# On-device check that the edges arrive sorted by destination, with a conditional counting sort into node blocks, ahead of the GNN edge-table setup

A Trainium2 kernel in raw Bass, reviewed for correctness before it was run.

## The reference

~~~python
import numpy as np
import jax
import jax.numpy as jnp
def _softmax(x, axis=-1):
    return jax.nn.softmax(x, axis=axis)
def _gelu(x):
    return jax.nn.gelu(x, approximate=True)
def _silu(x):
    return jax.nn.silu(x)
def _sigmoid(x):
    return jax.nn.sigmoid(x)
def _layernorm(x, axis=-1, eps=1e-05):
    m = jnp.mean(x, axis=axis, keepdims=True)
    v = jnp.var(x, axis=axis, keepdims=True)
    return (x - m) / jnp.sqrt(v + eps)
def _scatter_add(tgt, idx, src, axis=0):
    return tgt.at[idx].add(src)
def _segment_sum(src, seg, n):
    return jax.ops.segment_sum(src, seg, n)
kernel_name = 'mk_gnn_preln_d1_gnn_r8_7851a4'
def setup_inputs(seed: int=0):
    np.random.seed(seed)
    _w = jnp.asarray
    def _rec_inputs():
        import jax
        import jax.numpy as jnp
        _gk = jax.random.key(seed)
        x = -0.000202 + 1 * jax.random.normal(jax.random.fold_in(_gk, 1), (12500, 128), jnp.float32)
        src = jax.random.randint(jax.random.fold_in(_gk, 2), (200000,), 0, 12500, jnp.int32)
        dst = jnp.minimum((12500 * jax.random.uniform(jax.random.fold_in(_gk, 3), (200000,)) ** 2.0).astype(jnp.int32), 99999)
        _o = jnp.argsort(dst, stable=True)
        src = src[_o]
        dst = dst[_o]
        return (x, src, dst)
    x, src, dst = _rec_inputs()
    def _L0_gnn_setup():
        import jax, jax.numpy as jnp
        import numpy as np
        N, E = (6250, 100000)
        IN_C, HID, OUT_C = (128, 256, 128)
        EPS = 1e-05
        def _sage_conv(x, src, dst, Wl, bl, Wr):
            agg = jax.ops.segment_sum(x[src], dst, num_segments=x.shape[0])
            deg = jax.ops.segment_sum(jnp.ones_like(dst, dtype=x.dtype), dst, num_segments=x.shape[0])
            mean = agg / jnp.maximum(deg, 1.0)[:, None]
            return mean @ Wl + bl + x @ Wr
        def _batchnorm(x, g, b):
            m = jnp.mean(x, axis=0)
            v = jnp.mean((x - m) ** 2, axis=0)
            return (x - m) * jax.lax.rsqrt(v + EPS) * g + b
        key = jax.random.key(seed)
        ks = jax.random.split(key, 16)
        x = jax.random.normal(ks[0], (N, IN_C), dtype=jnp.float32)
        edge_index = jax.random.randint(ks[1], (2, E), 0, N, dtype=jnp.int64)
        def lin(k, fan_in, fan_out):
            bound = 1.0 / np.sqrt(fan_in)
            return jax.random.uniform(k, (fan_in, fan_out), jnp.float32, -bound, bound)
        return {'x': x, 'edge_index': edge_index, 'Wl0': lin(ks[2], IN_C, HID), 'bl0': jnp.zeros((HID,), jnp.float32), 'Wr0': lin(ks[3], IN_C, HID), 'g0': jnp.ones((HID,), jnp.float32), 'b0': jnp.zeros((HID,), jnp.float32), 'Wl1': lin(ks[4], HID, HID), 'bl1': jnp.zeros((HID,), jnp.float32), 'Wr1': lin(ks[5], HID, HID), 'g1': jnp.ones((HID,), jnp.float32), 'b1': jnp.zeros((HID,), jnp.float32), 'Wl2': lin(ks[6], HID, OUT_C), 'bl2': jnp.zeros((OUT_C,), jnp.float32), 'Wr2': lin(ks[7], HID, OUT_C)}
    _L0_gnn_all = _L0_gnn_setup()
    _L0_gnn_in = {k: v for k, v in _L0_gnn_all.items() if k in ('Wl0', 'bl0', 'Wr0', 'g0', 'b0', 'Wl1', 'bl1', 'Wr1', 'g1', 'b1', 'Wl2', 'bl2', 'Wr2')}
    del _L0_gnn_all
    return {'x': x, 'src': src, 'dst': dst, 'L0_gnn_Wl0': _L0_gnn_in['Wl0'], 'L0_gnn_bl0': _L0_gnn_in['bl0'], 'L0_gnn_Wr0': _L0_gnn_in['Wr0'], 'L0_gnn_g0': _L0_gnn_in['g0'], 'L0_gnn_b0': _L0_gnn_in['b0'], 'L0_gnn_Wl1': _L0_gnn_in['Wl1'], 'L0_gnn_bl1': _L0_gnn_in['bl1'], 'L0_gnn_Wr1': _L0_gnn_in['Wr1'], 'L0_gnn_g1': _L0_gnn_in['g1'], 'L0_gnn_b1': _L0_gnn_in['b1'], 'L0_gnn_Wl2': _L0_gnn_in['Wl2'], 'L0_gnn_bl2': _L0_gnn_in['bl2'], 'L0_gnn_Wr2': _L0_gnn_in['Wr2']}
def reference(x, src, dst, L0_gnn_Wl0, L0_gnn_bl0, L0_gnn_Wr0, L0_gnn_g0, L0_gnn_b0, L0_gnn_Wl1, L0_gnn_bl1, L0_gnn_Wr1, L0_gnn_g1, L0_gnn_b1, L0_gnn_Wl2, L0_gnn_bl2, L0_gnn_Wr2):
    import jax
    import jax.numpy as jnp
    def _L0_gnn_ref(x, edge_index, Wl0, bl0, Wr0, g0, b0, Wl1, bl1, Wr1, g1, b1, Wl2, bl2, Wr2):
        import jax, jax.numpy as jnp
        import numpy as np
        N, E = (6250, 100000)
        IN_C, HID, OUT_C = (128, 256, 128)
        EPS = 1e-05
        def _sage_conv(x, src, dst, Wl, bl, Wr):
            agg = jax.ops.segment_sum(x[src], dst, num_segments=x.shape[0])
            deg = jax.ops.segment_sum(jnp.ones_like(dst, dtype=x.dtype), dst, num_segments=x.shape[0])
            mean = agg / jnp.maximum(deg, 1.0)[:, None]
            return mean @ Wl + bl + x @ Wr
        def _batchnorm(x, g, b):
            m = jnp.mean(x, axis=0)
            v = jnp.mean((x - m) ** 2, axis=0)
            return (x - m) * jax.lax.rsqrt(v + EPS) * g + b
        src, dst = (edge_index[0], edge_index[1])
        h = _sage_conv(x, src, dst, Wl0, bl0, Wr0)
        h = jax.nn.relu(_batchnorm(h, g0, b0))
        h = _sage_conv(h, src, dst, Wl1, bl1, Wr1)
        h = jax.nn.relu(_batchnorm(h, g1, b1))
        return _sage_conv(h, src, dst, Wl2, bl2, Wr2)
    edge_index = jnp.stack([src, dst])
    h = jnp.maximum(_layernorm(x, axis=-1), 0.0)
    x = x + _L0_gnn_ref(h, edge_index, L0_gnn_Wl0, L0_gnn_bl0, L0_gnn_Wr0, L0_gnn_g0, L0_gnn_b0, L0_gnn_Wl1, L0_gnn_bl1, L0_gnn_Wr1, L0_gnn_g1, L0_gnn_b1, L0_gnn_Wl2, L0_gnn_bl2, L0_gnn_Wr2)
    return x
_drawn_inputs = setup_inputs
def setup_inputs(seed=0):
    import zlib
    import numpy as np
    out = dict(_drawn_inputs(seed))
    spreads = {'L0_gnn_bl0': (0.0, 0.1),
     'L0_gnn_g0': (1.0, 0.2),
     'L0_gnn_b0': (0.0, 0.1),
     'L0_gnn_bl1': (0.0, 0.1),
     'L0_gnn_g1': (1.0, 0.2),
     'L0_gnn_b1': (0.0, 0.1),
     'L0_gnn_bl2': (0.0, 0.1)}
    factors = {}
    for name, (base, spread) in spreads.items():
        noise = np.random.default_rng([zlib.crc32(name.encode()), seed]).standard_normal(out[name].shape)
        drawn = base * np.exp(spread * noise) if base else spread * noise
        out[name] = jnp.asarray(drawn.astype(out[name].dtype))
    for name, factor in factors.items():
        out[name] = (out[name] * factor).astype(out[name].dtype)
    return out
~~~

## The kernel before

This version passed the check below.

~~~python
import concourse.bass as bass
from concourse import mybir
from contextlib import ExitStack
P = 128
NODES = 12500
EDGES = 200000
IN_C, HID, OUT_C = 128, 256, 128
EPS = 1e-5
BLOCKS = -(-NODES // P)
PADDED = BLOCKS * P
LAST_ROWS = NODES - (BLOCKS - 1) * P
TILES = -(-EDGES // P)
WALK = TILES + BLOCKS - 1
KCH = -(-WALK // P)
STEPS = KCH * P
HALF = 8
PER_IT = 2 * HALF
ITERS = STEPS // PER_IT
TAB_ROWS = STEPS
PAD_EDGES = TAB_ROWS * P - EDGES
NO_NODE = 1 << 20
CH = 2 * P
CHUNKS = PADDED // CH
LAST_COLS = NODES - (CHUNKS - 1) * CH
def gnn_kernel(nc, x, src, dst, Wl0, bl0, Wr0, g0, b0, Wl1, bl1, Wr1, g1, b1, Wl2, bl2, Wr2, out):
    f32 = mybir.dt.float32
    i32 = mybir.dt.int32
    u32 = mybir.dt.uint32
    ALU = mybir.AluOpType
    ACT = mybir.ActivationFunctionType
    ds = bass.ds
    ctx = ExitStack()
    with ctx:
        def sb(name, shape, dt=f32):
            return ctx.enter_context(nc.sbuf_tensor(name, shape, dt))
        def sem(name):
            return ctx.enter_context(nc.semaphore(name))
        def dram(name, shape, dt=f32):
            return nc.dram_tensor(name, shape, dt, kind="Internal").ap()
        src_tab = dram("src_tab", [TAB_ROWS, P], i32)
        dst_tab = dram("dst_tab", [TAB_ROWS, P], i32)
        block_dram = dram("block_dram", [STEPS], i32)
        table = [dram("table0", [PADDED, IN_C]), dram("table1", [PADDED, HID]), dram("table2", [PADDED, OUT_C])]
        big = sb("big", [P, 3, PADDED])
        ring = sb("ring", [P, PER_IT, HID])
        onehot = sb("onehot", [P, PER_IT, P])
        idx_all = sb("idx_all", [P, STEPS], i32)
        rel_all = sb("rel_all", [P, STEPS])
        block_row = sb("block_row", [1, STEPS], i32)
        idx_now = sb("idx_now", [P, 2, HALF], i32)
        w0 = sb("w0", [P, 2, HID])
        w1 = sb("w1", [P, 2, 2, HID])
        w2 = sb("w2", [P, 2, 2 * OUT_C])
        cols = sb("cols", [P, 6, 2])
        bl2_all = sb("bl2_all", [P, OUT_C])
        iota_row = sb("iota_row", [P, P])
        part_col = sb("part_col", [P, 1])
        ident = sb("ident", [P, P])
        ones = sb("ones", [P, P])
        zeros = sb("zeros", [P, 1, CH])
        block_end = sb("block_end", [P, BLOCKS - 1])
        block_no = sb("block_no", [P, BLOCKS - 1])
        step_no = sb("step_no", [P, KCH])
        pads = sb("pads", [P, 2, P], i32)
        firsts = sb("firsts", [P, KCH], i32)
        firsts_f = sb("firsts_f", [P, KCH])
        ends = sb("ends", [P, BLOCKS - 1])
        block_of = sb("block_of", [P, KCH])
        first_node = sb("first_node", [P, KCH])
        first_node_i = sb("first_node_i", [P, KCH], i32)
        tile_no = sb("tile_no", [P, KCH], i32)
        stats = sb("stats", [P, 2 * CHUNKS, 6])
        rstd = sb("rstd", [P, BLOCKS])
        bn_mv = sb("bn_mv", [P, 2, 2])
        bn_scale = sb("bn_scale", [P, 2])
        bn_shift = sb("bn_shift", [P, 2])
        bn_tmp = sb("bn_tmp", [P, 2])
        row_stage = ring[:, 0:4, :].rearrange("p (u j) c -> p u j c", u=2)
        h_stage = ring[:, 8:12, :].rearrange("p (u j) c -> p u j c", u=2)
        src_nat = big[:, 2, 0:STEPS].bitcast(i32)
        dst_nat = big[:, 2, STEPS:2 * STEPS].bitcast(i32)
        src_f = big[:, 2, 2 * STEPS:3 * STEPS]
        rel_f = big[:, 2, 3 * STEPS:4 * STEPS]
        starts_below = big[:, 2, 4 * STEPS:4 * STEPS + KCH * (BLOCKS - 1)].rearrange("p (c b) -> p c b", c=KCH)
        below = big[:, 2, 6 * STEPS:6 * STEPS + KCH * (BLOCKS - 1)].rearrange("p (c b) -> p c b", c=KCH)
        res = big[:, 0, :].rearrange("p (b f) -> p b f", f=OUT_C)
        scratch = 6 * STEPS + KCH * (BLOCKS - 1)
        mv = big[:, 2, scratch:scratch + 2 * BLOCKS].rearrange("p (b s) -> p b s", s=2)
        nbias = big[:, 2, scratch + 2 * BLOCKS:scratch + 3 * BLOCKS]
        x_nat = big[:, 1, :].rearrange("p (b f) -> p b f", f=IN_C)
        ps = ctx.enter_context(nc.psum_tensor("ps", [P, 8, 512], f32))
        s_const = sem("s_const")
        s_pads = sem("s_pads")
        s_weights = sem("s_weights")
        s_x = sem("s_x")
        s_tabs = sem("s_tabs")
        s_firsts = sem("s_firsts")
        s_cmp = sem("s_cmp")
        s_counts = sem("s_counts")
        s_ids = sem("s_ids")
        s_brow_out = sem("s_brow_out")
        s_brow = sem("s_brow")
        s_nat = sem("s_nat")
        s_natf = sem("s_natf")
        s_edgeT = sem("s_edgeT")
        s_edges = sem("s_edges")
        s_dve = sem("s_dve")
        s_lnst = sem("s_lnst")
        s_var = sem("s_var")
        s_sd = sem("s_sd")
        s_lncoef = sem("s_lncoef")
        s_h0 = sem("s_h0")
        s_h0T = sem("s_h0T")
        s_h0ev = sem("s_h0ev")
        s_h0_out = [sem(f"s_h0_out{u}") for u in range(2)]
        s_tables = sem("s_tables")
        s_zero = sem("s_zero")
        s_idx = sem("s_idx")
        s_half = sem("s_half")
        s_rows = [sem(f"s_rows{h}") for h in range(2)]
        s_hot = sem("s_hot")
        s_sum = sem("s_sum")
        s_acc = sem("s_acc")
        s_mean = sem("s_mean")
        s_inv = sem("s_inv")
        s_zmm = sem("s_zmm")
        s_z = sem("s_z")
        s_bnst = sem("s_bnst")
        s_bnvar = sem("s_bnvar")
        s_bnsd = sem("s_bnsd")
        s_bn = sem("s_bn")
        s_h = sem("s_h")
        s_rowmm = sem("s_rowmm")
        s_selfmm = sem("s_selfmm")
        s_rowev = sem("s_rowev")
        s_selfev = sem("s_selfev")
        s_row_out = [sem(f"s_row_out{u}") for u in range(2)]
        s_h2 = sem("s_h2")
        s_pmm = sem("s_pmm")
        s_pev = sem("s_pev")
        s_p_out = [sem(f"s_p_out{u}") for u in range(2)]
        s_x2 = [sem(f"s_x2{u}") for u in range(2)]
        s_x2b = sem("s_x2b")
        s_r2 = sem("s_r2")
        s_out = sem("s_out")
        EVEN, ODD = (CHUNKS + 1) // 2, CHUNKS // 2
        def each_chunk(eng, body, peeled=1):
            for t in range(peeled):
                body(2 * t, 0, t)
                body(2 * t + 1, 1, t)
            with eng.Fori(peeled, CHUNKS // 2) as t:
                for u in range(2):
                    body(t * 2 + u, u, t)
            body(CHUNKS - 1, 0, CHUNKS // 2)
        def wait(eng, s, value):
            if not isinstance(value, int) or value > 0:
                eng.wait_ge(s, value)
        def last_chunk(n):
            return isinstance(n, int) and n == CHUNKS - 1
        block = ctx.enter_context(nc.Block())
        @block.sync
        def _(sp):
            flat = [tab.rearrange("t e -> (t e)") for tab in (src_tab, dst_tab)]
            for tab, edges in zip(flat, (src, dst)):
                sp.dma_start(tab[0:EDGES].rearrange("(a n) -> a n", a=16),
                             edges.rearrange("(a n) -> a n", a=16)).then_inc(s_tabs, 16)
            full = PAD_EDGES // P
            left = PAD_EDGES - full * P
            sp.wait_ge(s_pads, 3)
            for k, tab in enumerate(flat):
                sp.dma_start(tab[EDGES:EDGES + full * P].rearrange("(a n) -> a n", n=P),
                             pads[0:full, k, :]).then_inc(s_tabs, 16)
                sp.dma_start(tab[EDGES + full * P:EDGES + full * P + left].rearrange("(a n) -> a n", a=1),
                             pads[0:1, k, 0:left]).then_inc(s_tabs, 16)
            xb = x[0:(BLOCKS - 1) * P, :].rearrange("(b p) f -> p b f", p=P)
            sp.dma_start(x_nat[:, 0:BLOCKS - 1, :], xb).then_inc(s_x, 16)
            sp.dma_start(x_nat[0:LAST_ROWS, BLOCKS - 1, :], x[(BLOCKS - 1) * P:NODES, :]).then_inc(s_x, 16)
            sp.wait_ge(s_tabs, 16 * 6)
            with nc.allow_non_contiguous_dma(reason="one word of each tile"):
                sp.dma_start(firsts[:, :], dst_tab[:, 0].rearrange("(c p) -> p c", p=P)).then_inc(s_firsts, 16)
            sp.wait_ge(s_ids, 1)
            with nc.allow_non_contiguous_dma(reason="one word a step"):
                sp.dma_start(block_dram.rearrange("(c p) -> p c", p=P), first_node_i[:, :]).then_inc(s_brow_out, 16)
            sp.wait_ge(s_brow_out, 16)
            sp.dma_start(block_row[0:1, :], block_dram.rearrange("(a n) -> a n", a=1)).then_inc(s_brow, 16)
            tb0 = table[0].rearrange("(b p) f -> p b f", p=P)
            def store_h0(n, u, t):
                sp.wait_ge(s_h0, (n + 1) * 2)
                sp.dma_start(tb0[:, ds(n * 2, 2), :],
                             h_stage[:, u].rearrange("p j c -> p (j c)")[:, 0:CH].rearrange("p (j f) -> p j f", j=2)
                             ).then_inc(s_h0_out[u], 16)
            each_chunk(sp, store_h0)
            sp.wait_ge(s_h0_out[0], 16 * EVEN)
            sp.wait_ge(s_h0_out[1], 16 * ODD)
            sp.sem_inc(s_tables, 1)
            tb1 = table[1].rearrange("(b p) f -> p b f", p=P)
            def store_1(n, u, t):
                sp.wait_ge(s_rowev, n + 1)
                sp.dma_start(tb1[:, ds(n * 2, 2), :], row_stage[:, u]).then_inc(s_row_out[u], 16)
            each_chunk(sp, store_1)
            sp.wait_ge(s_row_out[0], 16 * EVEN)
            sp.wait_ge(s_row_out[1], 16 * ODD)
            sp.sem_inc(s_tables, 1)
            sp.wait_ge(s_sum, 2 + 2 * 2 * ITERS)
            tb2 = table[2].rearrange("(b p) f -> p b f", p=P)
            def load_x_store_2(n, u, t):
                wait(sp, s_r2, n - 1)
                if last_chunk(n):
                    sp.dma_start(row_stage[:, u, 1, 0:P], x[n * CH:n * CH + P, :]).then_inc(s_x2[u], 16)
                    sp.dma_start(row_stage[0:LAST_ROWS, u, 1, P:2 * P], x[n * CH + P:NODES, :]).then_inc(s_x2[u], 16)
                else:
                    sp.dma_start(row_stage[:, u, 1, :].rearrange("p (j f) -> p j f", j=2),
                                 x[ds(n * CH, CH), :].rearrange("(j p) f -> p j f", p=P)).then_inc(s_x2[u], 16)
                sp.wait_ge(s_pev, n + 1)
                sp.dma_start(tb2[:, ds(n * 2, 2), :],
                             row_stage[:, u, 0, :].rearrange("p (j f) -> p j f", j=2)).then_inc(s_p_out[u], 16)
            each_chunk(sp, load_x_store_2)
            sp.wait_ge(s_p_out[0], 16 * EVEN)
            sp.wait_ge(s_p_out[1], 16 * ODD)
            sp.sem_inc(s_tables, 1)
            sp.wait_ge(s_acc, PER_IT + 3 * PER_IT * ITERS)
            body_rows = (BLOCKS - 1) * P
            sp.dma_start(out[0:body_rows, :].rearrange("(b p) f -> p b f", p=P),
                         res[:, 0:BLOCKS - 1, :]).then_inc(s_out, 16)
            sp.dma_start(out[body_rows:NODES, :], res[0:LAST_ROWS, BLOCKS - 1, :]).then_inc(s_out, 16)
            sp.wait_ge(s_out, 32)
        @block.gpsimd
        def _(pool):
            pool.memset(pads[:, 0, :], 0).then_inc(s_pads, 1)
            pool.memset(pads[:, 1, :], NO_NODE).then_inc(s_pads, 1)
            pool.memset(x_nat[:, BLOCKS - 1, :], 0.0).then_inc(s_pads, 1)
            f = dict(allow_small_or_imprecise_dtypes=True)
            pool.iota(iota_row[:, :], [[1, P]], base=0, channel_multiplier=0, **f).then_inc(s_const, 1)
            pool.iota(part_col[:, :], [[0, 1]], base=0, channel_multiplier=1, **f).then_inc(s_const, 1)
            pool.iota(block_end[:, :], [[P, BLOCKS - 1]], base=P, channel_multiplier=0, **f).then_inc(s_const, 1)
            pool.iota(block_no[:, :], [[1, BLOCKS - 1]], base=0, channel_multiplier=0, **f).then_inc(s_const, 1)
            pool.iota(step_no[:, :], [[P, KCH]], base=0, channel_multiplier=1, **f).then_inc(s_const, 1)
            pool.memset(ones[:, :], 1.0).then_inc(s_const, 1)
            pool.memset(zeros[:, :, :], 0.0).then_inc(s_const, 1)
            pool.wait_ge(s_ids, 1)
            for c in range(KCH):
                for tab, nat in ((src_tab, src_nat), (dst_tab, dst_nat)):
                    pool.indirect_dma_start(
                        out=nat[:, c * P:(c + 1) * P], out_offset=None, in_=tab[:, :],
                        in_offset=bass.IndirectOffsetOnAxis(ap=tile_no[:, c:c + 1].bitcast(u32), axis=0),
                    ).then_inc(s_nat, 16)
            for layer in range(3):
                width = table[layer].shape[1]
                pool.wait_ge(s_tables, layer + 1)
                with pool.Fori(0, ITERS) as i:
                    for h in range(2):
                        pool.wait_ge(s_idx, i * 2 + (2 * ITERS * layer + h + 1))
                        pool.sem_inc(s_half, 1)
                        for j in range(HALF):
                            pool.indirect_dma_start(
                                out=ring[:, h * HALF + j, 0:width], out_offset=None, in_=table[layer][:, :],
                                in_offset=bass.IndirectOffsetOnAxis(ap=idx_now[:, h, j:j + 1].bitcast(u32), axis=0),
                            ).then_inc(s_rows[h], 16)
        @block.scalar
        def _(act):
            for k, w in enumerate((Wl0, Wr0)):
                act.dma_start(w0[:, k, :], w).then_inc(s_weights, 16)
            for k, w in enumerate((Wl1, Wr1)):
                act.dma_start(w1[:, k], w.rearrange("(k p) n -> p k n", p=P)).then_inc(s_weights, 16)
            for k, w in enumerate((Wl2, Wr2)):
                act.dma_start(w2[:, :, k * OUT_C:(k + 1) * OUT_C],
                              w.rearrange("(k p) n -> p k n", p=P)).then_inc(s_weights, 16)
            with nc.allow_non_contiguous_dma(reason="vectors over the features"):
                for k, v in enumerate((bl0, g0, b0, bl1, g1, b1)):
                    act.dma_start(cols[:, k, :], v.rearrange("(m p) -> p m", p=P)).then_inc(s_weights, 16)
            act.dma_start(bl2_all[:, :], bl2.rearrange("(a n) -> a n", a=1).to_broadcast([P, OUT_C])).then_inc(s_weights, 16)
            act.wait_ge(s_var, 1)
            nc.scalar.activation(rstd[:, :], rstd[:, :], ACT.Sqrt).then_inc(s_sd, 1)
            act.wait_ge(s_lncoef, 1)
            def normalise(n, u, t):
                wait(act, s_h0T, n - 1)
                wait(act, s_h0_out[u], t * 16)
                for j in range(2):
                    b = n * 2 + j
                    nc.scalar.activation(h_stage[:, u, 0, j * P:(j + 1) * P],
                                         x_nat[:, ds(b, 1), :].rearrange("p a f -> p (a f)"), ACT.Relu,
                                         bias=nbias[:, ds(b, 1)], scale=rstd[:, ds(b, 1)]).then_inc(s_h0, 1)
            each_chunk(act, normalise)
            act.wait_ge(s_h0, BLOCKS)
            nc.scalar.activation(big[:, 1, :].rearrange("p (n c) -> p n c", c=CH),
                                 zeros[:, :, :].to_broadcast([P, CHUNKS, CH]), ACT.Copy).then_inc(s_zero, 1)
            def stage_indices(layer):
                with act.Fori(0, ITERS) as i:
                    for h in range(2):
                        act.wait_ge(s_sum, i * 2 + (2 * ITERS * layer + h + 1))
                        nc.scalar.activation(idx_now[:, h, :], idx_all[:, ds(i * PER_IT + h * HALF, HALF)],
                                             ACT.Copy).then_inc(s_idx, 1)
            act.wait_ge(s_edges, 2)
            act.wait_ge(s_weights, 16 * 13)
            act.wait_ge(s_h0T, CHUNKS)
            stage_indices(0)
            def evacuate_z(n, u, t):
                act.wait_ge(s_zmm, n + 1)
                for m in range(2):
                    nc.scalar.activation(big[:, m, ds(n * CH, CH)], ps[:, u, m * CH:(m + 1) * CH], ACT.Identity,
                                         bias=cols[:, 0, m:m + 1]).then_inc(s_z, 1)
            each_chunk(act, evacuate_z)
            def batch_norm_sd(layer):
                act.wait_ge(s_bnvar, layer + 1)
                nc.scalar.activation(bn_tmp[:, :], bn_tmp[:, :], ACT.Sqrt).then_inc(s_bnsd, 1)
                act.wait_ge(s_bn, layer + 1)
            def relu_chunk(n, u, staged):
                for m in range(2):
                    nc.scalar.activation(h_stage[:, u, m, :], big[:, m, ds(n * CH, CH)], ACT.Relu,
                                         bias=bn_shift[:, m:m + 1], scale=bn_scale[:, m:m + 1]).then_inc(staged, 1)
            def relu_1(n, u, t):
                wait(act, s_selfmm, n - 1)
                relu_chunk(n, u, s_h)
            batch_norm_sd(0)
            each_chunk(act, relu_1)
            act.wait_ge(s_selfmm, CHUNKS)
            stage_indices(1)
            def relu_2(n, u, t):
                wait(act, s_pmm, n - 1)
                relu_chunk(n, u, s_h2)
            batch_norm_sd(1)
            each_chunk(act, relu_2)
            act.wait_ge(s_pmm, CHUNKS)
            act.wait_ge(s_r2, CHUNKS)
            stage_indices(2)
        @block.tensor
        def _(pe):
            pe.sem_inc(s_sum, 2)
            pe.wait_ge(s_const, 7)
            pe.wait_ge(s_cmp, KCH)
            for c in range(KCH):
                last = nc.tensor.matmul(ps[:, 0, 0:BLOCKS - 1], ones[:, :], starts_below[:, c, :],
                                        start=(c == 0), stop=(c == KCH - 1))
            last.then_inc(s_counts, 1)
            pe.wait_ge(s_natf, KCH + 1)
            for k, nat in enumerate((src_f, rel_f)):
                for c in range(KCH):
                    last = nc.tensor.transpose(ps[:, 4 * k + c // 4, (c % 4) * P:(c % 4 + 1) * P],
                                               nat[:, c * P:(c + 1) * P], ident[:, :])
                last.then_inc(s_edgeT, 1)
            def transpose_h0(n, u, t):
                pe.wait_ge(s_h0, (n + 1) * 2)
                wait(pe, s_h0ev, n - 1)
                for j in range(2):
                    last = nc.tensor.transpose(ps[:, u, j * P:(j + 1) * P], h_stage[:, u, 0, j * P:(j + 1) * P],
                                               ident[:, :])
                last.then_inc(s_h0T, 1)
            pe.wait_ge(s_edges, 2)
            each_chunk(pe, transpose_h0)
            pe.wait_ge(s_h0ev, CHUNKS)
            def sum_edges(layer):
                with pe.Fori(0, ITERS) as i:
                    for h in range(2):
                        pe.wait_ge(s_hot, i * 2 + (2 * ITERS * layer + h + 1))
                        pe.wait_ge(s_rows[h], i * (16 * HALF) + 16 * HALF * (ITERS * layer + 1))
                        pe.wait_ge(s_acc, i * PER_IT + (PER_IT * ITERS * layer + HALF * (h + 1)))
                        for j in range(HALF):
                            k = h * HALF + j
                            step = ps[:, k // 2, (k % 2) * 256:(k % 2) * 256 + 256]
                            if layer == 2:
                                last = nc.tensor.matmul(step[:, 0:P], onehot[:, k, :], ring[:, k, 0:OUT_C],
                                                        start=True, stop=True)
                                continue
                            second = ones[:, :] if layer == 0 else ring[:, k, P:2 * P]
                            nc.tensor.matmul(step[:, 0:P], ring[:, k, 0:P], onehot[:, k, :], start=True, stop=True)
                            last = nc.tensor.matmul(step[:, P:2 * P], second, onehot[:, k, :], start=True, stop=True)
                        last.then_inc(s_sum, 1)
            sum_edges(0)
            pe.wait_ge(s_weights, 16 * 13)
            pe.wait_ge(s_acc, PER_IT + PER_IT * ITERS)
            def z_chunk(n, u, t):
                pe.wait_ge(s_mean, n + 1)
                wait(pe, s_z, (n - 1) * 2)
                for m in range(2):
                    zm = ps[:, u, m * CH:(m + 1) * CH]
                    nc.tensor.matmul(zm, w0[:, 0, m * P:(m + 1) * P], big[:, 1, ds(n * CH, CH)], start=True, stop=False)
                    last = nc.tensor.matmul(zm, w0[:, 1, m * P:(m + 1) * P], big[:, 0, ds(n * CH, CH)],
                                            start=False, stop=True)
                last.then_inc(s_zmm, 1)
            each_chunk(pe, z_chunk)
            pe.wait_ge(s_z, 2 * CHUNKS)
            def rows_and_self(n, u, t):
                pe.wait_ge(s_h, (n + 1) * 2)
                wait(pe, s_rowev, n - 1)
                for j in range(2):
                    for k in range(2):
                        last = nc.tensor.matmul(ps[:, u, j * HID:(j + 1) * HID], h_stage[:, u, k, j * P:(j + 1) * P],
                                                w1[:, 0, k, :], start=(k == 0), stop=(k == 1))
                last.then_inc(s_rowmm, 1)
                wait(pe, s_selfev, (n - 1) * 2)
                for m in range(2):
                    for k in range(2):
                        last = nc.tensor.matmul(ps[:, 4 + u, m * CH:(m + 1) * CH], w1[:, 1, k, m * P:(m + 1) * P],
                                                h_stage[:, u, k, :], start=(k == 0), stop=(k == 1))
                last.then_inc(s_selfmm, 1)
            each_chunk(pe, rows_and_self)
            pe.wait_ge(s_rowev, CHUNKS)
            pe.wait_ge(s_selfev, 2 * CHUNKS)
            sum_edges(1)
            pe.wait_ge(s_acc, PER_IT + 2 * PER_IT * ITERS)
            def rows_2(n, u, t):
                pe.wait_ge(s_h2, (n + 1) * 2)
                wait(pe, s_r2, n - 1)
                for j in range(2):
                    for k in range(2):
                        last = nc.tensor.matmul(ps[:, u, j * 2 * OUT_C:(j + 1) * 2 * OUT_C],
                                                h_stage[:, u, k, j * P:(j + 1) * P], w2[:, k, :],
                                                start=(k == 0), stop=(k == 1))
                last.then_inc(s_pmm, 1)
            each_chunk(pe, rows_2)
            pe.wait_ge(s_r2, CHUNKS)
            sum_edges(2)
        @block.vector
        def _(dve):
            V = nc.vector
            done = [0]
            def link(ins):
                done[0] += 1
                ins.then_inc(s_dve, 1)
                dve.wait_ge(s_dve, done[0])
            dve.sem_inc(s_acc, PER_IT)
            dve.wait_ge(s_const, 7)
            link(V.tensor_scalar(ident[:, :], iota_row[:, :], part_col[:, 0:1], None, ALU.is_equal))
            dve.wait_ge(s_firsts, 16)
            link(V.tensor_copy(firsts_f[:, :], firsts[:, :]))
            for c in range(KCH):
                V.tensor_scalar(starts_below[:, c, :], block_end[:, :], firsts_f[:, c:c + 1], None,
                                ALU.is_gt).then_inc(s_cmp, 1)
            dve.wait_ge(s_counts, 1)
            link(V.tensor_scalar(ends[:, :], ps[:, 0, 0:BLOCKS - 1], 1.0, None, ALU.max))
            link(V.tensor_tensor(ends[:, :], ends[:, :], block_no[:, :], ALU.add))
            for c in range(KCH):
                left = V.tensor_scalar(below[:, c, :], ends[:, :], step_no[:, c:c + 1], 0.0, ALU.is_le, ALU.add,
                                       accum_out=block_of[:, c:c + 1])
                if c == KCH - 1:
                    link(left)
            link(V.tensor_scalar(first_node[:, :], block_of[:, :], float(P), None, ALU.mult))
            V.tensor_copy(first_node_i[:, :], first_node[:, :])
            link(V.tensor_tensor(tile_no[:, :], step_no[:, :], block_of[:, :], ALU.subtract))
            dve.sem_inc(s_ids, 1)
            dve.wait_ge(s_x, 32)
            with dve.Fori(0, CHUNKS) as n:
                for j in range(2):
                    V.bn_stats(stats[:, ds(n * 2 + j, 1), :].rearrange("p a s -> p (a s)"),
                               x_nat[:, ds(n * 2 + j, 1), :].rearrange("p a f -> p (a f)")).then_inc(s_lnst, 1)
            dve.wait_ge(s_lnst, BLOCKS)
            half_diff = mv[:, :, 1]
            link(V.tensor_tensor(mv[:, :, 0], stats[:, :, 1], stats[:, :, 4], ALU.add))
            link(V.tensor_scalar(mv[:, :, 0], mv[:, :, 0], 0.5, None, ALU.mult))
            link(V.tensor_tensor(half_diff, mv[:, :, 0], stats[:, :, 4], ALU.subtract))
            link(V.tensor_tensor(half_diff, half_diff, half_diff, ALU.mult))
            link(V.tensor_tensor(rstd[:, :], stats[:, :, 2], stats[:, :, 5], ALU.add))
            link(V.scalar_tensor_tensor(out=rstd[:, :], in0=rstd[:, :], scalar=1.0 / IN_C, in1=half_diff,
                                        op0=ALU.mult, op1=ALU.add))
            V.tensor_scalar(rstd[:, :], rstd[:, :], EPS, None, ALU.add).then_inc(s_var, 1)
            dve.wait_ge(s_sd, 1)
            link(V.reciprocal(rstd[:, :], rstd[:, :]))
            V.scalar_tensor_tensor(out=nbias[:, :], in0=mv[:, :, 0], scalar=-1.0, in1=rstd[:, :],
                                   op0=ALU.mult, op1=ALU.mult).then_inc(s_lncoef, 1)
            dve.wait_ge(s_nat, 16 * 2 * KCH)
            V.tensor_copy(src_f, src_nat).then_inc(s_natf, 1)
            for c in range(KCH):
                V.tensor_scalar(rel_f[:, c * P:(c + 1) * P], dst_nat[:, c * P:(c + 1) * P], first_node[:, c:c + 1],
                                None, ALU.subtract).then_inc(s_natf, 1)
            flat_ps = ps[:, :, :].rearrange("p a b -> p (a b)")
            for k, to in enumerate((idx_all, rel_all)):
                dve.wait_ge(s_edgeT, k + 1)
                V.tensor_copy(to[:, :], flat_ps[:, k * 2048:k * 2048 + STEPS]).then_inc(s_edges, 1)
            def keep_h0T(n, u, t):
                dve.wait_ge(s_h0T, n + 1)
                V.tensor_copy(big[:, 0, ds(n * CH, CH)], ps[:, u, 0:CH]).then_inc(s_h0ev, 1)
            each_chunk(dve, keep_h0T)
            dve.wait_ge(s_brow, 16)
            dve.wait_ge(s_edges, 2)
            V.memset(big[:, 2, :], 0.0).then_inc(s_zero, 1)
            dve.wait_ge(s_zero, 2)
            def hot(layer, i, h, j, node):
                if j == 0:
                    dve.wait_ge(s_sum, i * 2 + (2 * ITERS * layer + h + 1))
                k = h * HALF + j
                rel = rel_all[:, ds(i * PER_IT + k, 1)]
                if layer == 0:
                    ins = V.tensor_scalar(onehot[:, k, :], iota_row[:, :], rel, None, ALU.is_equal)
                else:
                    ins = V.scalar_tensor_tensor(out=onehot[:, k, :], in0=iota_row[:, :], scalar=rel,
                                                 in1=big[:, 2, ds(node, P)], op0=ALU.is_equal, op1=ALU.mult)
                if j == HALF - 1:
                    ins.then_inc(s_hot, 1)
            def accumulate(layer, i, h, j, node):
                if j == 0:
                    dve.wait_ge(s_sum, i * 2 + (2 * ITERS * layer + h + 3))
                k = h * HALF + j
                dve.wait_ge(s_acc, i * PER_IT + (PER_IT * ITERS * layer + PER_IT + k))
                step = ps[:, k // 2, (k % 2) * 256:(k % 2) * 256 + 256]
                if layer == 2:
                    sums = big[:, 0, ds(node, P)]
                    V.tensor_tensor(sums, sums, step[:, 0:P], ALU.add).then_inc(s_acc, 1)
                else:
                    first = 1 if layer == 0 else 0
                    sums = big[:, first:first + 2, ds(node, P)]
                    V.tensor_tensor(sums, sums, step.rearrange("p (m c) -> p m c", m=2), ALU.add).then_inc(s_acc, 1)
            def nodes_of(first, count):
                _, values = nc.values_load_multi_w_load_instructions(
                    block_row[0:1, ds(first, count)], engines=[mybir.EngineType.DVE],
                    min_val=0, max_val=PADDED - P,
                    skip_runtime_bounds_check_because="a step's block is a count of at most BLOCKS - 1 ends")
                return values
            def sum_edges(layer):
                nodes = nodes_of(0, PER_IT)
                for h in range(2):
                    for j in range(HALF):
                        hot(layer, 0, h, j, nodes[h * HALF + j])
                with dve.Fori(0, ITERS - 1) as i:
                    nodes = nodes_of(i * PER_IT, 2 * PER_IT)
                    for h in range(2):
                        for j in range(HALF):
                            accumulate(layer, i, h, j, nodes[h * HALF + j])
                            hot(layer, i + 1, h, j, nodes[PER_IT + h * HALF + j])
                nodes = nodes_of(STEPS - PER_IT, PER_IT)
                for h in range(2):
                    for j in range(HALF):
                        accumulate(layer, ITERS - 1, h, j, nodes[h * HALF + j])
                dve.wait_ge(s_acc, PER_IT + PER_IT * ITERS * (layer + 1))
            sum_edges(0)
            link(V.tensor_scalar(big[:, 2, :], big[:, 2, :], 1.0, None, ALU.max))
            def mean(n, u, t):
                inv = big[:, 2, ds(n * CH, CH)]
                V.reciprocal(inv, inv).then_inc(s_inv, 1)
                dve.wait_ge(s_inv, n + 1)
                V.tensor_tensor(big[:, 1, ds(n * CH, CH)], big[:, 1, ds(n * CH, CH)], big[:, 2, ds(n * CH, CH)],
                                ALU.mult).then_inc(s_mean, 1)
            each_chunk(dve, mean)
            def chunk_stats(n):
                c = LAST_COLS if last_chunk(n) else CH
                for m in range(2):
                    V.bn_stats(stats[:, ds(n + m * CHUNKS, 1), :].rearrange("p a s -> p (a s)"),
                               big[:, m, ds(n * CH, c)]).then_inc(s_bnst, 1)
            def stats_z(n, u, t):
                dve.wait_ge(s_z, (n + 1) * 2)
                chunk_stats(n)
            each_chunk(dve, stats_z)
            def batch_norm(layer):
                dve.wait_ge(s_bnst, 2 * CHUNKS * (layer + 1))
                for m in range(2):
                    link(V.bn_aggr(bn_mv[:, m, :],
                                   stats[:, m * CHUNKS:(m + 1) * CHUNKS, :].rearrange("p a s -> p (a s)")))
                V.tensor_scalar(bn_tmp[:, :], bn_mv[:, :, 1], EPS, None, ALU.add).then_inc(s_bnvar, 1)
                dve.wait_ge(s_bnsd, layer + 1)
                link(V.reciprocal(bn_tmp[:, :], bn_tmp[:, :]))
                link(V.tensor_tensor(bn_scale[:, :], bn_tmp[:, :], cols[:, 3 * layer + 1, :], ALU.mult))
                link(V.tensor_tensor(bn_tmp[:, :], bn_mv[:, :, 0], bn_scale[:, :], ALU.mult))
                V.tensor_tensor(bn_shift[:, :], cols[:, 3 * layer + 2, :], bn_tmp[:, :], ALU.subtract).then_inc(s_bn, 1)
            dve.wait_ge(s_weights, 16 * 13)
            batch_norm(0)
            def keep_rows_1(n, u, t):
                dve.wait_ge(s_rowmm, n + 1)
                wait(dve, s_row_out[u], t * 16)
                V.tensor_copy(row_stage[:, u].rearrange("p j c -> p (j c)"), ps[:, u, :]).then_inc(s_rowev, 1)
                dve.wait_ge(s_selfmm, n + 1)
                for m in range(2):
                    V.tensor_scalar(big[:, m, ds(n * CH, CH)], ps[:, 4 + u, m * CH:(m + 1) * CH], cols[:, 3, m:m + 1],
                                    None, ALU.add).then_inc(s_selfev, 1)
            each_chunk(dve, keep_rows_1)
            dve.wait_ge(s_selfev, 2 * CHUNKS)
            sum_edges(1)
            with dve.Fori(0, CHUNKS - 1) as n:
                chunk_stats(n)
            chunk_stats(CHUNKS - 1)
            batch_norm(1)
            def keep_rows_2(n, u, t):
                dve.wait_ge(s_x2[u], 16 * t + (32 if last_chunk(n) else 16))
                xs = row_stage[:, u, 1, :].rearrange("p (j f) -> p j f", j=2)
                V.tensor_tensor(xs, xs, bl2_all[:, :].rearrange("p (a f) -> p a f", a=1).to_broadcast([P, 2, OUT_C]),
                                ALU.add).then_inc(s_x2b, 1)
                dve.wait_ge(s_pmm, n + 1)
                wait(dve, s_p_out[u], t * 16)
                both = ps[:, u, :].rearrange("p (j c) -> p j c", j=2)
                V.tensor_copy(row_stage[:, u, 0, :].rearrange("p (j f) -> p j f", j=2),
                              both[:, :, 0:OUT_C]).then_inc(s_pev, 1)
                dve.wait_ge(s_x2b, n + 1)
                V.tensor_tensor(res[:, ds(n * 2, 2), :], both[:, :, OUT_C:2 * OUT_C], xs, ALU.add).then_inc(s_r2, 1)
            each_chunk(dve, keep_rows_2)
            dve.wait_ge(s_r2, CHUNKS)
            sum_edges(2)
_INS = ["x", "src", "dst", "L0_gnn_Wl0", "L0_gnn_bl0", "L0_gnn_Wr0", "L0_gnn_g0", "L0_gnn_b0", "L0_gnn_Wl1",
        "L0_gnn_bl1", "L0_gnn_Wr1", "L0_gnn_g1", "L0_gnn_b1", "L0_gnn_Wl2", "L0_gnn_bl2", "L0_gnn_Wr2"]
def kernel(**inputs):
    import numpy as _np
    import concourse.bacc as _bacc
    from concourse import mybir as _mybir
    from concourse.bass_utils import run_bass_kernel_spmd as _run
    nc = _bacc.Bacc("TRN2", target_bir_lowering=False, num_devices=1)
    arrays, args = {}, []
    for name in _INS:
        a = _np.ascontiguousarray(inputs[name])
        arrays[f"in_{name}"] = a
        args.append(nc.dram_tensor(f"in_{name}", a.shape, _mybir.dt.from_np(a.dtype), kind="ExternalInput").ap())
    args.append(nc.dram_tensor("out_0", (NODES, OUT_C), _mybir.dt.float32, kind="ExternalOutput").ap())
    gnn_kernel(nc, *args)
    r = _run(nc, [arrays], core_ids=[0])
    return r.results[0]["out_0"]
~~~

## The change

The earlier kernel relied on `dst` arriving sorted. This version compares each destination with its successor, sums the descents over all partitions with a matmul, and keeps the total in `unsorted`. If the total is above zero, SP, Pool, PE and DVE enter a branch that counts edges per 128-node bucket, forms bucket offsets by a scan, and scatters every edge to its place in `src_tab` and `dst_tab`. Sorted input skips the branch and continues with the existing block walk.

~~~diff
--- before.py
+++ after.py
@@ -17,8 +17,9 @@
 PER_IT = 2 * HALF
 ITERS = STEPS // PER_IT
 TAB_ROWS = STEPS
 PAD_EDGES = TAB_ROWS * P - EDGES
+BUCKETS = BLOCKS + 1
 NO_NODE = 1 << 20
 CH = 2 * P
 CHUNKS = PADDED // CH
 LAST_COLS = NODES - (CHUNKS - 1) * CH
@@ -37,9 +38,9 @@
             return ctx.enter_context(nc.semaphore(name))
         def dram(name, shape, dt=f32):
             return nc.dram_tensor(name, shape, dt, kind="Internal").ap()
         src_tab = dram("src_tab", [TAB_ROWS, P], i32)
-        dst_tab = dram("dst_tab", [TAB_ROWS, P], i32)
+        dst_tab = dram("dst_tab", [TAB_ROWS + 1, P], i32)
         block_dram = dram("block_dram", [STEPS], i32)
         table = [dram("table0", [PADDED, IN_C]), dram("table1", [PADDED, HID]), dram("table2", [PADDED, OUT_C])]
         big = sb("big", [P, 3, PADDED])
         ring = sb("ring", [P, PER_IT, HID])
@@ -74,8 +75,9 @@
         bn_mv = sb("bn_mv", [P, 2, 2])
         bn_scale = sb("bn_scale", [P, 2])
         bn_shift = sb("bn_shift", [P, 2])
         bn_tmp = sb("bn_tmp", [P, 2])
+        unsorted = sb("unsorted", [P, 1], i32)
         row_stage = ring[:, 0:4, :].rearrange("p (u j) c -> p u j c", u=2)
         h_stage = ring[:, 8:12, :].rearrange("p (u j) c -> p u j c", u=2)
         src_nat = big[:, 2, 0:STEPS].bitcast(i32)
         dst_nat = big[:, 2, STEPS:2 * STEPS].bitcast(i32)
@@ -83,8 +85,19 @@
         rel_f = big[:, 2, 3 * STEPS:4 * STEPS]
         starts_below = big[:, 2, 4 * STEPS:4 * STEPS + KCH * (BLOCKS - 1)].rearrange("p (c b) -> p c b", c=KCH)
         below = big[:, 2, 6 * STEPS:6 * STEPS + KCH * (BLOCKS - 1)].rearrange("p (c b) -> p c b", c=KCH)
         res = big[:, 0, :].rearrange("p (b f) -> p b f", f=OUT_C)
+        dst_here, dst_next = (big[:, 0, k * STEPS:(k + 1) * STEPS].bitcast(i32) for k in range(2))
+        falls = big[:, 0, 2 * STEPS:3 * STEPS]
+        src_by_edge, dst_by_edge = (big[:, 0, k * STEPS:(k + 1) * STEPS].bitcast(i32) for k in range(2, 4))
+        bucket_i = big[:, 0, 4 * STEPS:5 * STEPS].bitcast(i32)
+        bucket = big[:, 0, 5 * STEPS:6 * STEPS]
+        sort_area = big[:, 0, 6 * STEPS:6 * STEPS + 8 * P].rearrange("p (k n) -> p k n", n=P)
+        in_bucket, counts, base, before, earlier, bucket_no = (sort_area[:, k, 0:BUCKETS] for k in range(6))
+        is_before = sort_area[:, 6, :]
+        fall_sum, place = sort_area[:, 7, 0:1], sort_area[:, 7, 1:2]
+        place_i = sort_area[:, 7, 2:3].bitcast(i32)
+        moved = sort_area[:, 7, 3:5].bitcast(i32)
         scratch = 6 * STEPS + KCH * (BLOCKS - 1)
         mv = big[:, 2, scratch:scratch + 2 * BLOCKS].rearrange("p (b s) -> p b s", s=2)
         nbias = big[:, 2, scratch + 2 * BLOCKS:scratch + 3 * BLOCKS]
         x_nat = big[:, 1, :].rearrange("p (b f) -> p b f", f=IN_C)
@@ -93,8 +106,20 @@
         s_pads = sem("s_pads")
         s_weights = sem("s_weights")
         s_x = sem("s_x")
         s_tabs = sem("s_tabs")
+        s_check = sem("s_check")
+        s_falls = sem("s_falls")
+        s_fallsum = sem("s_fallsum")
+        s_unsorted = sem("s_unsorted")
+        s_by_edge = sem("s_by_edge")
+        s_onehot = sem("s_onehot")
+        s_tally = sem("s_tally")
+        s_tallied = sem("s_tallied")
+        s_place = sem("s_place")
+        s_begin = sem("s_begin")
+        s_moved = sem("s_moved")
+        s_order = sem("s_order")
         s_firsts = sem("s_firsts")
         s_cmp = sem("s_cmp")
         s_counts = sem("s_counts")
         s_ids = sem("s_ids")
@@ -104,8 +129,9 @@
         s_natf = sem("s_natf")
         s_edgeT = sem("s_edgeT")
         s_edges = sem("s_edges")
         s_dve = sem("s_dve")
+        s_sort = sem("s_sort")
         s_lnst = sem("s_lnst")
         s_var = sem("s_var")
         s_sd = sem("s_sd")
         s_lncoef = sem("s_lncoef")
@@ -156,8 +182,11 @@
             if not isinstance(value, int) or value > 0:
                 eng.wait_ge(s, value)
         def last_chunk(n):
             return isinstance(n, int) and n == CHUNKS - 1
+        def if_unsorted(eng):
+            eng.wait_ge(s_unsorted, 1)
+            return eng.If(nc.values_load(unsorted[0:1, 0:1], engines=[eng.engine], min_val=0, max_val=STEPS * P) > 0)
         block = ctx.enter_context(nc.Block())
         @block.sync
         def _(sp):
             flat = [tab.rearrange("t e -> (t e)") for tab in (src_tab, dst_tab)]
@@ -171,14 +200,23 @@
                 sp.dma_start(tab[EDGES:EDGES + full * P].rearrange("(a n) -> a n", n=P),
                              pads[0:full, k, :]).then_inc(s_tabs, 16)
                 sp.dma_start(tab[EDGES + full * P:EDGES + full * P + left].rearrange("(a n) -> a n", a=1),
                              pads[0:1, k, 0:left]).then_inc(s_tabs, 16)
+            sp.dma_start(dst_tab[TAB_ROWS:TAB_ROWS + 1, :], pads[0:1, 1, :]).then_inc(s_tabs, 16)
             xb = x[0:(BLOCKS - 1) * P, :].rearrange("(b p) f -> p b f", p=P)
             sp.dma_start(x_nat[:, 0:BLOCKS - 1, :], xb).then_inc(s_x, 16)
             sp.dma_start(x_nat[0:LAST_ROWS, BLOCKS - 1, :], x[(BLOCKS - 1) * P:NODES, :]).then_inc(s_x, 16)
-            sp.wait_ge(s_tabs, 16 * 6)
+            sp.wait_ge(s_tabs, 16 * 7)
+            for to, first in ((dst_here, 0), (dst_next, 1)):
+                sp.dma_start(to.rearrange("p (c e) -> p c e", e=P),
+                             flat[1][first:first + STEPS * P].rearrange("(c p e) -> p c e", p=P, e=P)).then_inc(s_check, 16)
+            with if_unsorted(sp):
+                with nc.allow_non_contiguous_dma(reason="only for edges that come unsorted"):
+                    for tab, to in ((src_tab, src_by_edge), (dst_tab, dst_by_edge)):
+                        sp.dma_start(to, tab[0:TAB_ROWS, :].rearrange("t e -> e t")).then_inc(s_by_edge, 16)
+            sp.wait_ge(s_order, 1)
             with nc.allow_non_contiguous_dma(reason="one word of each tile"):
-                sp.dma_start(firsts[:, :], dst_tab[:, 0].rearrange("(c p) -> p c", p=P)).then_inc(s_firsts, 16)
+                sp.dma_start(firsts[:, :], dst_tab[0:TAB_ROWS, 0].rearrange("(c p) -> p c", p=P)).then_inc(s_firsts, 16)
             sp.wait_ge(s_ids, 1)
             with nc.allow_non_contiguous_dma(reason="one word a step"):
                 sp.dma_start(block_dram.rearrange("(c p) -> p c", p=P), first_node_i[:, :]).then_inc(s_brow_out, 16)
             sp.wait_ge(s_brow_out, 16)
@@ -236,8 +274,19 @@
             pool.iota(block_no[:, :], [[1, BLOCKS - 1]], base=0, channel_multiplier=0, **f).then_inc(s_const, 1)
             pool.iota(step_no[:, :], [[P, KCH]], base=0, channel_multiplier=1, **f).then_inc(s_const, 1)
             pool.memset(ones[:, :], 1.0).then_inc(s_const, 1)
             pool.memset(zeros[:, :, :], 0.0).then_inc(s_const, 1)
+            with if_unsorted(pool):
+                with pool.Fori(0, TAB_ROWS) as t:
+                    pool.wait_ge(s_place, t + 1)
+                    pool.sem_inc(s_begin, 1)
+                    for k, tab in enumerate((src_tab, dst_tab)):
+                        pool.indirect_dma_start(
+                            out=tab[0:TAB_ROWS, :].rearrange("t (e a) -> (t e) a", a=1),
+                            out_offset=bass.IndirectOffsetOnAxis(ap=place_i.bitcast(u32), axis=0),
+                            in_=moved[:, k:k + 1], in_offset=None).then_inc(s_moved, 16)
+                    pool.wait_ge(s_moved, t * 32 + 32)
+            pool.sem_inc(s_order, 1)
             pool.wait_ge(s_ids, 1)
             for c in range(KCH):
                 for tab, nat in ((src_tab, src_nat), (dst_tab, dst_nat)):
                     pool.indirect_dma_start(
@@ -326,8 +375,18 @@
         @block.tensor
         def _(pe):
             pe.sem_inc(s_sum, 2)
             pe.wait_ge(s_const, 7)
+            pe.wait_ge(s_falls, 1)
+            nc.tensor.matmul(ps[:, 0, 0:1], ones[:, :], fall_sum, start=True, stop=True).then_inc(s_fallsum, 1)
+            with if_unsorted(pe):
+                with pe.Fori(0, TAB_ROWS) as t:
+                    pe.wait_ge(s_onehot, t + 1)
+                    nc.tensor.matmul(ps[:, 0, 0:BUCKETS], ones[:, :], in_bucket, start=True, stop=True).then_inc(s_tally, 1)
+                with pe.Fori(TAB_ROWS, 2 * TAB_ROWS) as t:
+                    pe.wait_ge(s_onehot, t + 1)
+                    nc.tensor.matmul(ps[:, 0, 0:BUCKETS], ones[:, :], in_bucket, start=True, stop=True)
+                    nc.tensor.matmul(ps[:, 1, 0:BUCKETS], is_before, in_bucket, start=True, stop=True).then_inc(s_tally, 1)
             pe.wait_ge(s_cmp, KCH)
             for c in range(KCH):
                 last = nc.tensor.matmul(ps[:, 0, 0:BLOCKS - 1], ones[:, :], starts_below[:, c, :],
                                         start=(c == 0), stop=(c == KCH - 1))
@@ -412,16 +471,52 @@
             sum_edges(2)
         @block.vector
         def _(dve):
             V = nc.vector
-            done = [0]
-            def link(ins):
-                done[0] += 1
-                ins.then_inc(s_dve, 1)
-                dve.wait_ge(s_dve, done[0])
+            done = {s_dve: 0, s_sort: 0}
+            def link(ins, s=s_dve):
+                done[s] += 1
+                ins.then_inc(s, 1)
+                dve.wait_ge(s, done[s])
             dve.sem_inc(s_acc, PER_IT)
             dve.wait_ge(s_const, 7)
             link(V.tensor_scalar(ident[:, :], iota_row[:, :], part_col[:, 0:1], None, ALU.is_equal))
+            dve.wait_ge(s_check, 32)
+            link(V.tensor_tensor(falls, dst_next, dst_here, ALU.is_lt))
+            V.reduce_sum(fall_sum, falls, mybir.AxisListType.X).then_inc(s_falls, 1)
+            dve.wait_ge(s_fallsum, 1)
+            V.tensor_copy(unsorted[:, :], ps[:, 0, 0:1]).then_inc(s_unsorted, 1)
+            with if_unsorted(dve):
+                dve.wait_ge(s_by_edge, 32)
+                V.tensor_scalar(is_before, iota_row[:, :], part_col[:, 0:1], None, ALU.is_gt)
+                V.tensor_copy(bucket_no, iota_row[:, 0:BUCKETS])
+                V.memset(counts, 0.0)
+                link(V.tensor_scalar(bucket_i, dst_by_edge, P.bit_length() - 1, None, ALU.arith_shift_right), s_sort)
+                link(V.tensor_scalar(bucket, bucket_i, float(BUCKETS - 1), None, ALU.min), s_sort)
+                with dve.Fori(0, TAB_ROWS) as t:
+                    V.tensor_scalar(in_bucket, bucket_no, bucket[:, ds(t, 1)], None, ALU.is_equal).then_inc(s_onehot, 1)
+                    dve.wait_ge(s_tally, t + 1)
+                    V.tensor_tensor(counts, counts, ps[:, 0, 0:BUCKETS], ALU.add).then_inc(s_tallied, 1)
+                    dve.wait_ge(s_tallied, t + 1)
+                link(V.tensor_tensor_scan(base, ones[:, 0:BUCKETS], counts, 0.0, ALU.mult, ALU.add), s_sort)
+                link(V.tensor_tensor(base, base, counts, ALU.subtract), s_sort)
+                with dve.Fori(TAB_ROWS, 2 * TAB_ROWS) as t:
+                    V.tensor_scalar(in_bucket, bucket_no, bucket[:, ds(t - TAB_ROWS, 1)], None,
+                                    ALU.is_equal).then_inc(s_onehot, 1)
+                    dve.wait_ge(s_tally, t + 1)
+                    V.tensor_tensor(before, base, ps[:, 1, 0:BUCKETS], ALU.add).then_inc(s_tallied, 1)
+                    dve.wait_ge(s_tallied, t * 4 - (4 * TAB_ROWS - TAB_ROWS - 1))
+                    V.tensor_tensor(base, base, ps[:, 0, 0:BUCKETS], ALU.add)
+                    V.tensor_tensor(earlier, before, in_bucket, ALU.mult).then_inc(s_tallied, 1)
+                    dve.wait_ge(s_tallied, t * 4 - (4 * TAB_ROWS - TAB_ROWS - 2))
+                    V.reduce_sum(place, earlier, mybir.AxisListType.X).then_inc(s_tallied, 1)
+                    V.tensor_copy(moved[:, 0:1], src_by_edge[:, ds(t - TAB_ROWS, 1)])
+                    V.tensor_copy(moved[:, 1:2], dst_by_edge[:, ds(t - TAB_ROWS, 1)])
+                    dve.wait_ge(s_tallied, t * 4 - (4 * TAB_ROWS - TAB_ROWS - 3))
+                    V.tensor_copy(place_i, place).then_inc(s_tallied, 1)
+                    dve.wait_ge(s_tallied, t * 4 - (4 * TAB_ROWS - TAB_ROWS - 4))
+                    dve.sem_inc(s_place, 1)
+                    dve.wait_ge(s_moved, t * 32 - (TAB_ROWS * 32 - 32))
             dve.wait_ge(s_firsts, 16)
             link(V.tensor_copy(firsts_f[:, :], firsts[:, :]))
             for c in range(KCH):
                 V.tensor_scalar(starts_below[:, c, :], block_end[:, :], firsts_f[:, c:c + 1], None,
~~~

## The check

The check is the build for the chip, then a run in the instruction-level simulator with its race detector on. The run must end, and the outputs must be finite and agree with the reference within bounds. The ways it can end:

A. it passes
B. a data race: two accesses to the same memory (SBUF, PSUM or DRAM) that nothing orders, a PSUM bank conflict among them
C. a semaphore race: a wait that different increments can meet, or an increment or clear that is not ordered with a wait and can change what the wait sees
D. deadlock or hang: instructions wait on each other for ever, whether the build finds the cycle, the simulator stops, or the run times out
E. NaN or inf turns up in an output or on the way
F. wrong values: finite, but they differ from the reference by more than the check allows
G. a read of memory that was never written or still holds another tile's data, or an access out of bounds
H. the build refuses the kernel: no space, an operand or instruction that the hardware rules do not allow, or a check of the builder such as low-precision accumulation
I. the chip stops the program with an error

## The review, before the run

**Path taken.** `setup_inputs` sorts `dst`, so every adjacent comparison is 0. The pads are `NO_NODE` = 1<<20, larger than any node. The extra row `dst_tab[TAB_ROWS]` supplies element 212992, the last one `dst_next` reads. The Trainium skill's "VectorE: DVE Perf Modes" gives integer operands as exact below 2^24, so `is_lt` is exact. `unsorted` is therefore 0 and every branch is skipped.

**Initialisation.** The edges fill 0..199999. The pads add 101·128 + 64 = 12992 words, up to 212992 = 1664·128, and the seventh DMA fills the next row. `s_tabs` receives 7·16 and SP waits for `16 * 7`. Both check tiles are fully written (13·128 = 1664 columns).

**Order on the always-run path.**
- `dst_here` and `dst_next`: two DMAs on `s_check`, and DVE waits for 32.
- `falls`: `link` waits before `reduce_sum` reads it.
- `fall_sum`: `s_falls` orders DVE before the PE read.
- `ps[:, 0, 0:1]`: `s_fallsum` orders PE before the DVE copy. PE's next write to bank 0 follows its own `wait_ge(s_unsorted, 1)`, so there is no bank conflict.
- `unsorted`: written once, and every engine that loads it waits on `s_unsorted` first, DVE included.
- `big[:, 0]` scratch: next written by DVE in `keep_h0T`, after the PE read is known to be complete. ACT does not touch that plane until layer 0 evacuation.

**Deadlock.** SP issues both check DMAs before its `If`. DVE needs `s_const` and `s_check` to raise `s_falls`, PE needs `s_falls` to raise `s_fallsum`, DVE then needs `s_fallsum` to raise `s_unsorted`, and Pool needs `s_unsorted`. Pool then raises `s_order` outside the branch, which releases SP's `firsts` load and then `s_ids`. There is no cycle.

**Counts across a skipped branch.** Code after the branch never waits on `s_place`, `s_moved`, `s_tally`, `s_tallied`, `s_onehot`, `s_by_edge` or `s_sort`. Links inside the branch use `s_sort`, so the static `s_dve` count stays true either way.

**Branch contents, which must still build.**
- `s_tallied`: 1664 after the first loop. The second loop's first waits are 6656 − 4991 = 1665, then 1666, 1667 and 1668, advancing by 4 each trip.
- `s_moved`: starts at 32 and ends at 53248. The existing `s_rows` already reaches 39936.
- `t - TAB_ROWS` stays in 0..1663. Register subtraction already occurs in `n - 1`.
- Transposed loads: 212992 words over 16 engines is 13312 descriptors each. The Trainium skill's "DMA: Bandwidth & Descriptors" allows 65,535. They are wrapped in `allow_non_contiguous_dma`.
- `is_before` as lhsT counts lower partitions in the same bucket, and the scan minus `counts` is the exclusive base. Each destination index is unique.
- `sort_area` ends at 6·1664 + 1024 = 11008, below 12544. The scatter target starts at offset 0 of its table.

**Space.** Adding the SBUF tensors with 32-byte padding gives about 212160 bytes per partition. The Trainium skill's "SBUF — State Buffer" gives about 208 KiB usable, which is 212992. `unsorted` adds only one small slot. About 75 semaphores are used, fewer than the 256 on the core, of which some are reserved.

**Numerics.** Layers, statistics and edge walk are unchanged. `firsts` is read from `dst_tab[0:TAB_ROWS, 0]`, with the same values as before.

**Least trust.** `if_unsorted` uses builder forms new to this kernel: `eng.If`, `nc.values_load` with its default bounds check, and `eng.engine`. The element scatter, `tensor_tensor_scan` and semaphore handles as dictionary keys are new too. A refusal of one of these at build is the likeliest failure. The sort never executes on these inputs, so a pass says little about it.

Chances: A 0.83, B 0.03, C 0.02, D 0.02, E 0.005, F 0.015, G 0.015, H 0.06, I 0.005.

Forecast: A

## The result

The version passed the check.

## An earlier try

An earlier version of this change deadlocked:

~~~text
DeadlockException: Deadlock detected!
simulate(): machine quiescent with 57 timeline(s) still parked — deadlock:
  core 0 I-1548: parked on SemWait { wait: SyncWait { sync_type: semaphore, id: 127, ant_name: Some("s_dve"), wait_mode: sem_ge_imm, wait_value: Some(7), wait_reg: None }, receive_overhead_ns: 7 }
  core 0 I-1549: parked on DeviceAcquire { device: Engine { engine: DVE, component: WAIT_STAGE }, role: OTHER, parts: DeviceParts { mask: 65535, mode: 0 } }
  core 0 I-1550: parked on DeviceAcquire { device: Engine { engine: DVE, component: WAIT_STAGE }, role: OTHER, parts: DeviceParts { mask: 65535, mode: 0 } }
  core 0 I-1551: parked on DeviceAcquire { device: Engine { engine: DVE, component: WAIT_STAGE }, role: OTHER, parts: DeviceParts { mask: 65535, mode: 0 } }
  core 0 I-1552: parked on DeviceAcquire { device: Engine { engine: DVE, component: WAIT_STAGE }, role: OTHER, parts: DeviceParts { mask: 65535, mode: 0 } }
  core 0 I-1553: parked on DeviceAcquire { device: Engine { engine: DVE, component: WAIT_STAGE }, role: OTHER, parts: DeviceParts { mask: 65535, mode: 0 } }
[cut]
~~~

From that version to this one:

~~~diff
--- before.py
+++ after.py
@@ -130,6 +130,7 @@
         s_edgeT = sem("s_edgeT")
         s_edges = sem("s_edges")
         s_dve = sem("s_dve")
+        s_sort = sem("s_sort")
         s_lnst = sem("s_lnst")
         s_var = sem("s_var")
         s_sd = sem("s_sd")
@@ -471,11 +472,11 @@
         @block.vector
         def _(dve):
             V = nc.vector
-            done = [0]
-            def link(ins):
-                done[0] += 1
-                ins.then_inc(s_dve, 1)
-                dve.wait_ge(s_dve, done[0])
+            done = {s_dve: 0, s_sort: 0}
+            def link(ins, s=s_dve):
+                done[s] += 1
+                ins.then_inc(s, 1)
+                dve.wait_ge(s, done[s])
             dve.sem_inc(s_acc, PER_IT)
             dve.wait_ge(s_const, 7)
             link(V.tensor_scalar(ident[:, :], iota_row[:, :], part_col[:, 0:1], None, ALU.is_equal))
@@ -489,15 +490,15 @@
                 V.tensor_scalar(is_before, iota_row[:, :], part_col[:, 0:1], None, ALU.is_gt)
                 V.tensor_copy(bucket_no, iota_row[:, 0:BUCKETS])
                 V.memset(counts, 0.0)
-                link(V.tensor_scalar(bucket_i, dst_by_edge, P.bit_length() - 1, None, ALU.arith_shift_right))
-                link(V.tensor_scalar(bucket, bucket_i, float(BUCKETS - 1), None, ALU.min))
+                link(V.tensor_scalar(bucket_i, dst_by_edge, P.bit_length() - 1, None, ALU.arith_shift_right), s_sort)
+                link(V.tensor_scalar(bucket, bucket_i, float(BUCKETS - 1), None, ALU.min), s_sort)
                 with dve.Fori(0, TAB_ROWS) as t:
                     V.tensor_scalar(in_bucket, bucket_no, bucket[:, ds(t, 1)], None, ALU.is_equal).then_inc(s_onehot, 1)
                     dve.wait_ge(s_tally, t + 1)
                     V.tensor_tensor(counts, counts, ps[:, 0, 0:BUCKETS], ALU.add).then_inc(s_tallied, 1)
                     dve.wait_ge(s_tallied, t + 1)
-                link(V.tensor_tensor_scan(base, ones[:, 0:BUCKETS], counts, 0.0, ALU.mult, ALU.add))
-                link(V.tensor_tensor(base, base, counts, ALU.subtract))
+                link(V.tensor_tensor_scan(base, ones[:, 0:BUCKETS], counts, 0.0, ALU.mult, ALU.add), s_sort)
+                link(V.tensor_tensor(base, base, counts, ALU.subtract), s_sort)
                 with dve.Fori(TAB_ROWS, 2 * TAB_ROWS) as t:
                     V.tensor_scalar(in_bucket, bucket_no, bucket[:, ds(t - TAB_ROWS, 1)], None,
                                     ALU.is_equal).then_inc(s_onehot, 1)
~~~

## Which parts matter

Each of these was run through the same check:

- the change without its part at lines 178 to 240 (from `sp.wait_ge(s_tabs, 16 * 6)`) of the kernel before: was refused by the build ("ValueError: Cannot solve for c in group ["c", "p"]. input_dims = [["c", "p"]], input_shape = [1665], assignments = {"p": 128} /   line 675, in kernel: gnn_kernel(nc, *args) /   line 190, in gnn_kernel: @block.sync")
- the change without its part at lines 330 to 424 (from `pe.wait_ge(s_cmp, KCH)`) of the kernel before: deadlocked ("DeadlockException: Deadlock detected! / simulate(): machine quiescent with 57 timeline(s) still parked — deadlock: /   core 0 I-1398: parked on SemWait { wait: SyncWait { sync_type: semaphore, id: 117, ant_name: Some("s_firsts"), wait_mode: sem_ge_imm, wait_value: Some(16), wait_reg: None }, receive_overhead_ns: 7 }")

## Why

On the checked input the new code has to do two things. It must measure that the edges are sorted, and it must leave every later wait satisfiable when the branch is skipped. `setup_inputs` sorts `dst`, the pads are `NO_NODE`, and so `unsorted` is 0.

**The static count in `link`.** The earlier try decides this place. There, Python counted every `link` into `s_dve`, taken or not. In DVE code order these are the `ident` link (1), the `falls` link (2), four links inside the branch (3 to 6), then `link(V.tensor_copy(firsts_f[:, :], firsts[:, :]))` (7).

With the branch skipped, `s_dve` receives its first two increments and then a third from the `firsts_f` copy, while the wait asks for 7. The tool shows `s_dve` with `wait_value: Some(7)`. Only `link` on DVE raises `s_dve`, and all further links stand behind that wait, so DVE waits on itself. The other entries printed are parked at DVE's wait stage behind it.

This version passes `s_sort` to the four branch links. The static count of `s_dve` is then the same on both paths, and nothing after the branch waits on `s_sort`.

**The chain that makes `unsorted`.** It is DMA to DVE (`s_check`, 32), DVE to PE (`s_falls`), PE to DVE (`s_fallsum`), and DVE to all four engines (`s_unsorted`).

The run without lines 330 to 424, which lacks both the PE and the DVE insertions, shows the dependence. In that run nobody raises `s_unsorted`. In code order on SP, the wait in `if_unsorted` comes before `sp.wait_ge(s_order, 1)` and the `firsts` load. DVE's `dve.wait_ge(s_firsts, 16)` therefore waits for a load that SP never reaches. The tool shows that DVE wait parked. SP's position is read from the code.

**The extra row.** `dst_next` reads one element past 1664·128, so `dst_tab` has 1665 rows. The run without lines 178 to 240 was refused because the old `dst_tab[:, 0]` cannot be split by 128 (`input_shape = [1665]`). The slice `dst_tab[0:TAB_ROWS, 0]` is therefore required.

**Release outside the branch.** `pool.sem_inc(s_order, 1)` stands after the `If`, so Pool raises it on either path. Placed inside the branch, it would leave SP waiting whenever the edges are sorted (not run).

**Memory.** PSUM bank 0 passes from PE to DVE by `s_fallsum`. It returns to PE only after PE's own wait on `s_unsorted`, which DVE raises from the copy that reads the bank. The scratch in `big[:, 0]` is rewritten by `keep_h0T` after DVE's wait on `s_fallsum`, which shows PE's read of `fall_sum` complete and, through PE's wait on `s_falls`, `reduce_sum` too. Without the wait in `if_unsorted`, an engine could load `unsorted` before it is written (not run).

**Not settled.** The pass shows that the branch builds. It does not show that the sort is right. The per-trip counts of `s_tallied`, `s_place` and `s_moved`, the integer shift, the scan and the element scatter were never executed on unsorted edges (not run). By reading, the counts agree: 1664 after the first loop, then waits of 1665 to 1668 on the first trip of the second loop.

## On a chip

With sorted edges, a chip run would exercise the same short path, so the sort would stay unproven there too. For unsorted edges the scatter needs unique indices: the Trainium skill's "DMA: Bandwidth & Descriptors" says that a destination repeated within one DMA keeps only one writer's data. That every `place_i` is distinct rests on the code alone.

## The review in hindsight

The forecast of A was right. The deciding step was "Links inside the branch use `s_sort`, so the static `s_dve` count stays true either way." That is exactly where the earlier try stopped, at a wait for 7.

The review also traced the `s_order` release outside the branch, which closes another way a skipped branch could hang. Its statement that Pool needs `s_unsorted` and then releases SP's `firsts` load is consistent with the run whose PE and DVE parts were left out; PE's wait on `s_falls` was absent from that run, so the run does not test it.

Under Numerics it named the slice `dst_tab[0:TAB_ROWS, 0]`, but only for its values; it did not say that the extra row makes that slice necessary and that the old line is refused by the build. The omission did no harm, since the slice is present.

The largest single share of the doubt (H, 0.06) went to a refusal at build, named as likeliest among builder forms new to the kernel. The build accepted them all. The closing caution that the sort never executes on these inputs still stands after the result.

## What to carry to other kernels

When instructions move under a run-time branch, look for every counter that Python advances while the code is traced. An increment that sits in a skipped branch but is counted in a later wait leaves that wait short, and the engine hangs if nothing else raises the semaphore. Give the branch a semaphore that nothing after the branch waits on, or make both paths add the same amount. Check that every signal awaited after the branch is raised on both paths. When a table gains a row, recheck each view that divides its full length.
